# A change to a kernel

A Trainium2 kernel in raw Bass. Each change is traced through the code before it is run; then its result is given, and at the end why.

## The inputs

From the reference program:

~~~python
kernel_name = 'mk_conv_attn_hybrid_d4_conv_nhwc128_r4_fb3479'
~~~

The reference program's inputs, by name, type and shape:

~~~text
x: float32 [4, 16, 16, 32]
L0_conv_w_qkv: float32 [32, 96]
L0_conv_b_qkv: float32 [96]
L0_conv_w_dw: float32 [96, 1, 3, 3]
L0_conv_b_dw: float32 [96]
L0_conv_pconv_off_w: float32 [4, 8, 8, 3, 3]
L0_conv_w_off: float32 [4, 18, 32]
L0_conv_b_off: float32 [4, 18]
L0_conv_pconv_mask_w: float32 [8, 8, 3, 3]
L0_conv_w_mask: float32 [9, 32]
L0_conv_b_mask: float32 [9]
L0_conv_w_proj: float32 [32, 32]
L0_conv_b_proj: float32 [32]
L1_conv_reduction_kernel: float32 [32, 4]
L1_conv_attention_kernel: float32 [4, 4]
L1_conv_conv_kernels: float32 [4, 3, 3, 32, 32]
L1_conv_bias: float32 [4, 32]
L1_conv_bn_scale: float32 [32]
L1_conv_bn_bias: float32 [32]
L1_conv_bn_mean: float32 [32]
L1_conv_bn_var: float32 [32]
L2_attn_Wq: float32 [32, 32]
L2_attn_Wk: float32 [32, 32]
L2_attn_Wv: float32 [32, 32]
L2_ffn_router_w: float32 [32, 8]
L2_ffn_router_b: float32 [8]
L2_ffn_expert_w: float32 [8, 32, 32]
L2_ffn_expert_b: float32 [8, 32]
L3_attn_mask: bool [4, 1024]
L3_attn_wq_w: float32 [512, 32]
L3_attn_wq_b: float32 [512]
L3_attn_wk_w: float32 [512, 32]
L3_attn_wk_b: float32 [512]
L3_attn_wv_w: float32 [512, 32]
L3_attn_wv_b: float32 [512]
L3_attn_dense_w: float32 [32, 512]
L3_attn_dense_b: float32 [32]
L3_ffn_sigma: float32 [16]
L3_ffn_phi: float32 [1024, 16]
L3_ffn_M_u: float32 [4, 3, 32, 32]
L3_ffn_M_phi_plus: float32 [4, 16, 32, 32]
L3_ffn_M_phi_minus: float32 [4, 16, 32, 32]
L3_ffn_log_weights: float32 [4]
L3_ffn_gumbel: float32 [4]
~~~

## The kernel

This version passes the check below. Parts that the changes do not touch are left out, as marked.

~~~python
from contextlib import ExitStack
import concourse.bass as bass
from concourse import mybir
F32 = mybir.dt.float32
BF16 = mybir.dt.bfloat16
ALU = mybir.AluOpType
ACT = mybir.ActivationFunctionType
AX = mybir.AxisListType
P = 128
B, H, W, C = 4, 16, 16, 32
N = H * W
NH = N // P
T = B * NH
G, HC, K2 = 4, 8, 9
J = G * K2
NOFF = J * 2 + K2
KV = 2 * HC
SLOT = 4 * KV
HP, WP = H + 2, W + 2
E = 8
NHEAD, D = 16, 32
HG = NHEAD * D // P
NF = 16
KU = 3
NSC = 4
STU = 2 * NF * D + KU * D
DH = NHEAD * D
HCOLS = 2 * P + 2
ROUND = 1.5 * 2.0 ** 23
BANK = 512
CST = (("ident", P), ("bmask", B), ("base", NH * 2 * J), ("boff", NOFF), ("pidx", 2), ("cs", 2 * NH),
# ... lines 32 to 34 left out
FRONT = (("wqkv", 3 * P), ("wdw", 27), ("bqkv", 3), ("bdw", 3), ("select", P), ("bmask8", B))
AROUND = (0, 1, 2, 3, 5, 6, 7, 8)
PWK = 5 * HC + C
# ... lines 38 to 41 left out
XT = P + 1
LAGS = P + XT
PARITY = 2 * 3 * (P // 2)
TURN = (("cs_out", N), ("expand", NHEAD * D))
NPART = 3 * NHEAD
def width(block):
    return sum(n for _, n in block)
def columns(tensor, block):
    out, at = {}, 0
    for name, n in block:
        out[name] = tensor[:, at:at + n]
        at += n
    return out
class Steps:
    def __init__(self, semaphore, names):
        self.sem, self.names, self.said = semaphore, names.split(), 0
        assert len(set(self.names)) == len(self.names)
    def __getitem__(self, name):
        return self.names.index(name) + 1
    def step(self, name):
        assert self.names[self.said] == name, (self.names[self.said], name)
        self.said += 1
        return 1
def hybrid(nc, x_ch, cst_d, front_d, pw_d, l1_d, attk_d, l2_d, moe_d, moeb_d, l3w_d, l3b_d, l3_d, turn_d, sigma_d, stu_d, toep_d, parity_d, out, DBG=()):
    with ExitStack() as ctx:
        def sb(name, shape, dt=F32):
            return ctx.enter_context(nc.sbuf_tensor(name, shape, dt))
        def sem(name):
            return ctx.enter_context(nc.semaphore(name))
# ... lines 71 to 91 left out
        ident = c["ident"]
        identb = sb("identb", [P, P], BF16)
# ... lines 94 to 186 left out
        expandb, den_parts = late_b[:, 12288:12288 + DH], late_b[:, 12800:12800 + T * P]
        den_ch, oc = late[0:32, 6912:6912 + T * P], late[0:2 * D, 7936:7936 + T * P]
        den, den_p = late[:, 4096:4096 + T * NHEAD], late_b[:, 2 * 4224:2 * 4224 + T * NPART]
# ... lines 190 to 200 left out
        ps = ctx.enter_context(nc.psum_tensor("ps", [P, 8, BANK], F32))
        d_x, d_cst, d_front, d_pw, d_l1, d_l2, d_moe, d_l3, d_stu, d_toep, d_parity, d_late, d_out = (
            sem("loaded_" + n) for n in ("x", "cst", "front", "pw", "l1", "l2", "moe", "l3", "stu", "toep", "parity", "late", "out"))
        v0 = Steps(sem("vector_front"), "identb neg1 pos1 base stats moments eps xg comp0 comp1 "
                   + " ".join(f"q{t}" for t in range(K2)) + " s20 s21 s30 s31 "
                   + " ".join(f"k{t} v{t}" for t in range(K2))
                   + " pos gate clamp near0 near1 near index rest0 rest1 rest2 rest3 low0 low1 low2 low3"
                   + " away hat0a hat0 gate1 sigmoid maskx hatm w4")
# ... lines 209 to 224 left out
        def unit_steps(u):
            names = []
            if 4 <= u <= T:
                names += [f"mixed{u - 4}"]
            if u >= 3:
                names += [f"w4p{u - 3}"]
            if 2 <= u < T + 2:
                names += [f"{n}{u - 2}" for n in ("dots", "wdots", "logit", "peak")]
            if u >= T:
                names += [f"mixed{u - 3}"]
            return names
        v1 = Steps(sem("vector_units"), " ".join(n for u in range(T + 3) for n in unit_steps(u)) + " inv att")
        t2 = Steps(sem("tensor_conv"), "attT proj poolred katt conv x2T")
        a2 = Steps(sem("scalar_conv"), "attT poolred kexp y1")
        v2 = Steps(sem("vector_conv"), "x1 stats moments eps xpad pool poolbd kmax kneg kinv katt mix0 mix1 mix2 mix3"
                   " mixbd0 mixbd1 mixbd2 bmix bsum binv bcent bshift x2 x2t")
        LN = "sum cen sq var eps ln "
        STACK = "ph pr pl s1b s2b "
        v3 = Steps(sem("vector_attn"), LN + "kc score0 " + " ".join(f"score{b + 1} first{b} second{b} neg{b}" for b in range(B - 1))
                   + f" first{B - 1} second{B - 1} neg{B - 1} sinv pt1 pt3 ctx x3")
        a3 = Steps(sem("scalar_attn"), "lnT qc vt " + " ".join(f"exp{b} exp{B + b}" for b in range(B)) + " pt0 pt2")
        t3 = Steps(sem("tensor_attn"), "lnT qc kc vt score0 score1 score2 score3 pt0 pt1 pt2 pt3 pv")
        v4 = Steps(sem("vector_moe"), LN + STACK + "rlog rgt req reqlt rsum rank rmax rsub chosen esel esum einv gated y ynorm x4")
        a4 = Steps(sem("scalar_moe"), "pm pd s1a s2a experts rexp")
        t4 = Steps(sem("tensor_moe"), "st0 st1 experts")
        v5 = Steps(sem("vector_linear"), LN + "cs0 cs1 " + STACK
                   + " ".join(f"fk{t} vs{t}" for t in range(T)) + " fq0 fq1 fq2 fq3 ks1 kv1 fq4 fq5 fq6 fq7 ks3 ksb kv3 bias"
                   + " dc1 cos0 cos1 den0 den1 deneps inv dh dr dm ds dl dp1 "
                   + " ".join(f"qn{i}" for i in range(8)) + " oc0 oc1 x5")
        a5 = Steps(sem("scalar_linear"), "pm pd s1a s2a expand " + " ".join(f"ek{t} vc{t}" for t in range(T))
                   + " eq0 eq1 kv0 eq2 eq3 eq4 eq5 kv2 eq6 eq7 dc0 dp0")
        t5 = Steps(sem("tensor_linear"), "st0 st1 " + " ".join(f"k{t} v{t}" for t in range(T))
                   + " q0 q1 kv0 q2 q3 kv1 q4 q5 kv2 q6 q7 kv3 den0 den1 denT dp0 dp1 " + " ".join(f"ex{i}" for i in range(8))
                   + " out0 out1 fold")
        tw = Steps(sem("tensor_weights"), "wd sel")
        aw = Steps(sem("scalar_weights"), "mhi sel0 sel1 sel2 mbh wdw0 wdb0 wdw1 wdb1 wdw2 wdb2 wdw3 wdb3 lhi lb1 lbh mmid mbm lmid lbm mw2m mw2h lw2m lw2h shi smid")
        gw = Steps(sem("pool_weights"), "mres mbres lres lbres mlow mblow llow lblow sres slow")
        vz = Steps(sem("vector_select"), "z zmax zneg zinv soft zgt zeq zeqlt zadd rank hard diff w lenp length win wrow wcol wpick nwpick")
        az = Steps(sem("scalar_select"), "exp")
        v6 = Steps(sem("vector_stu"), LN + "ph pr pl s1b " + " ".join(f"vm{t}" for t in range(T)) + " ar1 x6a x6")
        a6 = Steps(sem("scalar_stu"), "x5p pm pd s1a " + " ".join(f"vp{t}" for t in range(T)) + " ar0")
        t6 = Steps(sem("tensor_stu"), "x5p st0 st1 " + " ".join(f"v{t}" for t in range(T)) + " out")
        block = ctx.enter_context(nc.Block())
        img = lambda ap: ap.rearrange("p (y x) -> p y x", y=H)
        qkvp = qkv_pad[:].rearrange("p (j y x) -> p j y x", j=3, y=HP)
        q_mid = q_flat[:, W + 1:W + 1 + N]
        q_st = q_stack.rearrange("p (s y x) -> p s y x", s=2, y=H)
        xp = x1_pad[:].rearrange("p (y x) -> p y x", y=HP)
        kvv = kv[:].rearrange("p (j n) -> p j n", j=2)
        tabv = table[:].rearrange("p (q r s k d) -> p q r s k d", q=2, r=3, s=B * G, k=4)
        ohv = onehot[:].rearrange("p (u q j n) -> p u q j n", u=2, q=2, j=J)
        ixb = indexb[:].rearrange("p (u j n) -> p u j n", u=2, j=J)
        gv = gath.rearrange("p (r s d) -> p r s d", r=2, s=NH * J)
        tok = lambda ap: ap.rearrange("p (t c) -> p t c", t=T)
        tokhb = lambda ap: ap.rearrange("p (h b c) -> p h b c", b=B, h=NH)
        vcv = vcs.rearrange("p (t g n) -> p t g n", t=T, g=HG)
        fqv = fq.rearrange("p (g h b n) -> p g h b n", g=HG, h=NH, b=B)
        mcv = mcs.rearrange("p (g b s e) -> p g b s e", g=HG, b=B, s=2)
        partv = parts.rearrange("p (t r c) -> p t r c", t=T, r=4)
        NV = T - 3
        tce = lambda ap: ap.rearrange("p (t c e) -> p t c e", e=E, c=C)
        EB = (3, 4, 5, 6, 7, 0)
        psb = [ps[:, i, :].bitcast(BF16) for i in range(2)]
        arv = ar_v.rearrange("p (i t e) -> p i t e", i=KU, t=T)
        AR_BANK = 4
        SELECTED = ((2, 0, NF * D), (3, NF * D, NF * D), (AR_BANK, 2 * NF * D, KU * D))
        WB = (0, 1, 6, 7)
        BROWS = slice(2 * C, 2 * C + 3)
        GRP = NH * J // 8
        def rep(ap, n):
            return ap.unsqueeze(len(ap.shape)).broadcast_to(list(ap.shape) + [n])
        groups = lambda u: ((u + 1) * J + 7) // 8
        EXP_AT = 6
        POOL_K, POOL_V = 6, 7
        def samples(u):
            return gv[:, u // NH % 2, u % NH * J:(u % NH + 1) * J, :].rearrange("p (g s) (k d) -> p g (s k) d", g=G, k=4)
        def keys_product(engine, u):
            q = q_tok[:, u * C:(u + 1) * C].rearrange("p (g d) -> p g d", g=G)
            return engine.tensor_tensor(out=prod_k.rearrange("p (g n d) -> p g n d", g=G, d=HC), in0=samples(u)[:, :, :, 0:HC],
                                        in1=q.unsqueeze(2).broadcast_to([P, G, 4 * K2, HC]), op=ALU.mult)
        def values_product(engine, u):
            w = w4p[:].rearrange("p (g n) -> p g n", g=G)
            return engine.tensor_tensor(out=prod_v.rearrange("p (g d n) -> p g d n", g=G, d=HC),
                                        in0=samples(u)[:, :, :, HC:KV].rearrange("p g n d -> p g d n"),
                                        in1=w.unsqueeze(2).broadcast_to([P, G, HC, 4 * K2]), op=ALU.mult)
        TB = (4, 5, 2, 3)
        IB = (0, 1, 6, 7)
        def shifted_queries(copy, r, s):
            tap = AROUND[4 * s + r]
            dy, dx = tap // 3 - 1, tap % 3 - 1
            rows, at = slice(r * C, (r + 1) * C), (dy + 1) * W + dx + 1
            cols = slice(max(0, -dx), W - max(0, dx))
            return copy(q_st[rows, s, :, cols], img(ps[rows, 7, at:at + N])[:, :, cols])
        def bias_hi(layer):
            return biasb[BROWS, 3072 * 2:3072 * 2 + 264] if layer == "m" else biasb[BROWS, 0:3 * DH]
        def bias_mid(layer):
            return biasb[BROWS, 3072 * 2 + 264:3072 * 2 + 528] if layer == "m" else biasb[BROWS, 3 * DH:6 * DH]
        def keys_sums(copy, hg):
            return copy(ks_sb[:, hg * 2 * B:(hg + 1) * 2 * B].rearrange("p (b s) -> p b s", b=B), ps[:, 4:8, 2 * P:HCOLS])
        def heads_products(copy, hg):
            acc = ps[:, 4:8, 0:2 * P].rearrange("p b (s r e) -> p b s r e", s=2, r=4)
            for r in range(4):
                rows = slice(r * D, (r + 1) * D)
                ins = copy(mcv[rows, hg], acc[rows, :, :, r, :])
            return ins
        @block.sync
        def _(sp):
# ... lines 332 to 346 left out
            sp.dma_start(parity, parity_d).then_inc(d_parity, 16)
            sp.wait_ge(t5.sem, t5["kv3"])
            sp.dma_start(toep, toep_d).then_inc(d_toep, 16)
            sp.wait_ge(v6.sem, v6["x6"])
# ... lines 351 to 353 left out
        def _(pool_e):
# ... lines 355 to 359 left out
            def power(out_ap, in_ap, exponent, name):
                nc.gpsimd.tensor_tensor(out=out_ap, in0=in_ap, in1=exponent, op=ALU.pow).then_inc(g0.sem, g0.step(name))
# ... lines 362 to 372 left out
            for u in range(max(POOL_K, POOL_V + 1)):
# ... lines 374 to 378 left out
                if 1 <= u <= POOL_V:
                    pool_e.wait_ge(v1.sem, v1[f"w4p{u - 1}"])
                    values_product(nc.gpsimd, u - 1).then_inc(s_pv, 1)
            def minus(out_ap, in_ap, part, name, after):
                steps, before = after
                pool_e.wait_ge(steps.sem, steps[before])
                nc.gpsimd.tensor_tensor(out=out_ap, in0=in_ap, in1=part, op=ALU.subtract).then_inc(gw.sem, gw.step(name))
            LROWS = slice(3 * C, P)
            pool_e.wait_ge(v2.sem, v2["eps"])
# ... lines 388 to 429 left out
        def _(act):
            act.dma_start(cst[:], cst_d).then_inc(d_cst, 16)
            def copy(out_ap, in_ap, steps, name, scale=1.0):
                nc.scalar.activation(out_ap, in_ap, ACT.Copy, scale=scale).then_inc(steps.sem, steps.step(name))
# ... lines 434 to 447 left out
            copy(q_tok[:].rearrange("p (b h c) -> p h b c", b=B, h=NH),
                 ps[:, 1, N:2 * N].rearrange("p (h b c) -> p h b c", h=NH, b=B), a0, "qtok", -HC ** -0.5)
            def tab(i, part):
                return tabv[:, i // 2, part, :, :, (i % 2) * HC:(i % 2 + 1) * HC]
            corner = lambda ap: ap.rearrange("p (k s d) -> p s k d", k=4, s=B * G)
# ... lines 453 to 459 left out
            def index_group(u, i):
                n = u * 9 + i
                act.wait_ge(s_bc, n + 1)
                if i == 0 and u >= 2:
                    act.wait_ge(s_oh, 2 * (u - 1))
                nc.scalar.activation(ixb[:, u % 2, 4 * i:4 * i + 4, :].rearrange("p j n -> p (j n)"),
                                     ps[:, IB[n % 4], :], ACT.Copy).then_inc(s_bce, 1)
            def sample_group(n):
                b, i = n // GRP, n % GRP
                act.wait_ge(s_gp, n + 1)
                if i in (0, 4) and b >= 2:
                    act.wait_ge(s_pv, (b - 2) * NH + 1 + (i > 0))
                nc.scalar.activation(gv[:, b % 2, 8 * i:8 * i + 8, :].rearrange("p s d -> p (s d)"),
                                     ps[:, 2 + n % 4, :], ACT.Copy).then_inc(s_ge, 1)
            def unit_exp(u):
                act.wait_ge(v1.sem, v1[f"peak{u}"])
                at = (u % NH * B + u // NH) * G
                for g in range(G):
                    ins = nc.scalar.activation(pexp[:, g * K2:(g + 1) * K2], logit[:, g * K2:(g + 1) * K2], ACT.Exp,
                                               scale=-1.0, bias=peak[:, g:g + 1], accum_out=psum_[:, at + g:at + g + 1])
                ins.then_inc(s_px, 1)
# ... lines 481 to 558 left out
            for b, h in ((b, h) for b in range(B) for h in range(NH)):
                t = h * B + b
                if h == 0:
                    act.wait_ge(v3.sem, v3[f"neg{b}"])
                keys = slice(0, P) if h == 0 else slice(P, 3 * P)
                nc.scalar.activation(pr[:, b, keys], sc[:, b, keys], ACT.Exp, bias=smax[:, t:t + 1],
                                     accum_out=ssum[:, t:t + 1]).then_inc(a3.sem, a3.step(f"exp{t}"))
# ... lines 566 to 568 left out
            def stacked(v, a, t, bias=True):
                act.wait_ge(v.sem, v["pr"])
                copy(partv[:, :, 1, :], tok(lsq), a, "pm")
                copy(partv[:, :, 3, :], partv[:, :, 0, :], a, "pd")
                act.wait_ge(t.sem, t["st0"])
                copy(stack1[:, 0:BANK], psb[0][:, 0:BANK], a, "s1a")
                if bias:
                    copy(stack2[0:2 * C, 0:BANK], psb[0][0:2 * C, 0:BANK], a, "s2a")
            stacked(v4, a4, t4)
            act.wait_ge(v4.sem, v4["rlog"])
# ... lines 579 to 582 left out
            copy(stu_w1, msel[:], aw, "shi")
            stacked(v5, a5, t5)
            copy(expandb[0:NPART, :], turns["expand"][0:NPART, :], a5, "expand")
            for t in range(T):
                h = t // B
                act.wait_ge(t5.sem, t5[f"k{t}"])
                nc.scalar.activation(fk[:, t * BANK:(t + 1) * BANK], ps[:, 2 * t % 8, :], ACT.Exp, bias=neg1[:])\
                    .then_inc(a5.sem, a5.step(f"ek{t}"))
                act.wait_ge(t5.sem, t5[f"v{t}"])
                copy(vcv[:, t, :, 0:P], ps[:, (2 * t + 1) % 8, :].rearrange("p (g n) -> p g n", g=HG), a5, f"vc{t}",
                     c["cs"][:, 2 * h:2 * h + 1])
            def act_copy(out_ap, in_ap):
                return nc.scalar.activation(out_ap, in_ap, ACT.Copy)
            for i in range(8):
                act.wait_ge(t5.sem, t5[f"q{i}"])
                nc.scalar.activation(fq[:, i * BANK:(i + 1) * BANK], ps[:, i % 4, :], ACT.Exp, bias=neg1[:])\
                    .then_inc(a5.sem, a5.step(f"eq{i}"))
                if i in (1, 5):
                    act.wait_ge(t5.sem, t5[f"kv{i // 2}"])
                    keys_sums(act_copy, i // 2)
                    heads_products(act_copy, i // 2).then_inc(a5.sem, a5.step(f"kv{i // 2}"))
            act.wait_ge(gw.sem, gw["sres"])
            copy(stu_w2, msel[:], aw, "smid")
            act.wait_ge(t5.sem, t5["den0"])
            copy(den_ch[:, 0:BANK], ps[0:32, 0, :], a5, "dc0")
            act.wait_ge(t5.sem, t5["dp0"])
            copy(den_parts[0:NPART, 0:BANK], psb[0][0:NPART, 0:BANK], a5, "dp0")
            act.wait_ge(t6.sem, t6["x5p"])
            copy(x5p, ps[:, 5, 0:N], a6, "x5p")
            stacked(v6, a6, t6, bias=False)
            for t in range(T):
                act.wait_ge(t6.sem, t6[f"v{t}"])
                copy(v_sum.rearrange("p (k t e) -> p k t e", k=NF, t=T)[:, :, t, :],
                     ps[:, 2 * (t % 3), :].rearrange("p (k e) -> p k e", k=NF), a6, f"vp{t}")
            copy(arv[:, :, 0:B, :], ps[:, 6, 0:B * KU * D].rearrange("p (b i e) -> p i b e", b=B, i=KU), a6, "ar0")
        @block.vector
        def _(dve):
            nv = nc.vector
            def layernorm(src, v, pool_step):
                X = tok(src)
                nv.reduce_sum(lsum[:], X, axis=AX.X).then_inc(v.sem, v.step("sum"))
                dve.wait_ge(v.sem, v["sum"])
# ... lines 625 to 635 left out
            def stacked(v, a, t, bias=True):
                dve.wait_ge(v.sem, v["ln"])
                nv.tensor_copy(partv[:, :, 0, :], tok(ln[:])).then_inc(v.sem, v.step("ph"))
                dve.wait_ge(v.sem, v["ph"])
                nv.tensor_tensor(out=tok(lsq), in0=tok(ln[:]), in1=partv[:, :, 0, :], op=ALU.subtract)\
                    .then_inc(v.sem, v.step("pr"))
                dve.wait_ge(a.sem, a["pm"])
                nv.tensor_tensor(out=partv[:, :, 2, :], in0=tok(lsq), in1=partv[:, :, 1, :], op=ALU.subtract)\
                    .then_inc(v.sem, v.step("pl"))
                dve.wait_ge(t.sem, t["st1"])
                nv.tensor_copy(stack1[:, BANK:], psb[1][:, 0:BANK]).then_inc(v.sem, v.step("s1b"))
                if bias:
                    nv.tensor_copy(stack2[0:2 * C, BANK:], psb[1][0:2 * C, 0:BANK]).then_inc(v.sem, v.step("s2b"))
            def moments_of(src, v):
                nv.bn_stats(stats[:], src).then_inc(v.sem, v.step("stats"))
                dve.wait_ge(v.sem, v["stats"])
                nv.bn_aggr(moments[:], stats[:]).then_inc(v.sem, v.step("moments"))
                dve.wait_ge(v.sem, v["moments"])
                nv.tensor_scalar(var_eps[:, 0:1], moments[:, 1:2], 1e-5, None, ALU.add).then_inc(v.sem, v.step("eps"))
            dve.wait_ge(d_cst, 16)
            nv.tensor_copy(identb[:], ident).then_inc(v0.sem, v0.step("identb"))
            nv.memset(neg1[:], -1.0).then_inc(v0.sem, v0.step("neg1"))
            nv.memset(pos1[:], 1.0).then_inc(v0.sem, v0.step("pos1"))
# ... lines 659 to 676 left out
            def tap_step(j, t, dst, name):
                win = qkvp[:, j, t // 3:t // 3 + H, t % 3:t % 3 + W]
                w = f["wdw"][:, j * K2 + t:j * K2 + t + 1]
                if t == 0:
                    nv.tensor_scalar(dst, win, w, f["bdw"][:, j:j + 1], ALU.mult, ALU.add)\
                        .then_inc(v0.sem, v0.step(name))
                else:
                    nv.scalar_tensor_tensor(out=dst, in0=win, scalar=w, in1=dst, op0=ALU.mult, op1=ALU.add)\
                        .then_inc(v0.sem, v0.step(name))
# ... lines 686 to 725 left out
            for i in range(4):
                dve.wait_ge(a0.sem, a0[f"high{i}"])
                nv.tensor_tensor(out=rst(i), in0=ps[:, TB[i], :].rearrange("p (k s d) -> p s k d", k=4, s=B * G),
                                 in1=tab(i, 0), op=ALU.subtract).then_inc(v0.sem, v0.step(f"rest{i}"))
            for i in range(4):
                dve.wait_ge(a0.sem, a0[f"mid{i}"])
                nv.tensor_tensor(out=tab(i, 2), in0=rst(i), in1=tab(i, 1), op=ALU.subtract)\
                    .then_inc(v0.sem, v0.step(f"low{i}"))
            def one_hots(u, half):
                js = slice(half * J // 2, (half + 1) * J // 2)
                dve.wait_ge(s_bce, 9 * u + (5 if half == 0 else 9))
                if u >= 2 and half == 0:
                    dve.wait_ge(s_un, u - 1)
                for q in range(2):
                    ins = nv.tensor_scalar(ohv[:, u % 2, q, js, :], ixb[:, u % 2, js, :], c["pidx"][:, q:q + 1],
                                           None, ALU.is_equal)
                ins.then_inc(s_oh, 1)
            def weights(u):
                dve.wait_ge(s_px, u + 1)
                nv.tensor_tensor(out=w4p[:].rearrange("p (n k) -> p n k", k=4),
                                 in0=w4[:, u * J * 4:(u + 1) * J * 4].rearrange("p (n k) -> p n k", k=4),
                                 in1=rep(pexp[:], 4), op=ALU.mult).then_inc(v1.sem, v1.step(f"w4p{u}"))
# ... lines 748 to 763 left out
            def attended(u):
                if u >= POOL_V:
                    dve.wait_ge(v1.sem, v1[f"w4p{u}"])
                    values_product(nv, u).then_inc(s_pv, 1)
                dve.wait_ge(s_pv, u + 1)
                b, h = u // NH, u % NH
                nv.reduce_sum(tokhb(att[:])[:, h, b, :], prod_v.rearrange("p (n k) -> p n k", k=4 * K2), axis=AX.X)\
                    .then_inc(v1.sem, v1.step(f"mixed{u}"))
            def attention(u):
                if 4 <= u <= T:
                    attended(u - 4)
                if u >= 3:
                    weights(u - 3)
                if 2 <= u < T + 2:
                    logits(u - 2)
                if u >= T:
                    attended(u - 3)
            for u in range(T):
                one_hots(u, 0)
                one_hots(u, 1)
                if u == 0:
                    nv.tensor_tensor(out=away, in0=pos, in1=near, op=ALU.subtract).then_inc(v0.sem, v0.step("away"))
                    dve.wait_ge(v0.sem, v0["away"])
                    nv.scalar_tensor_tensor(out=hat0, in0=away, scalar=-1.0, in1=away, op0=ALU.mult, op1=ALU.min).then_inc(v0.sem, v0.step("hat0a"))
# ... lines 788 to 792 left out
                    dve.wait_ge(v0.sem, v0["gate1"])
                    nv.reciprocal(gate_m[:], gate_m[:]).then_inc(v0.sem, v0.step("sigmoid"))
                    dve.wait_ge(v0.sem, v0["sigmoid"])
                    nv.tensor_copy(mask_x[:].rearrange("p (t g k) -> p t g k", t=T, g=G),
# ... lines 797 to 812 left out
                if u == 1:
                    dve.wait_ge(az.sem, az["exp"])
                    nv.reciprocal(zsum[:], zsum[:]).then_inc(vz.sem, vz.step("zinv"))
                    dve.wait_ge(vz.sem, vz["zinv"])
                    nv.tensor_scalar(soft[:], soft[:], zsum[:], None, ALU.mult).then_inc(vz.sem, vz.step("soft"))
# ... lines 818 to 832 left out
                    dve.wait_ge(vz.sem, vz["hard"])
                    nv.tensor_tensor(out=wsel[:], in0=hard[:], in1=soft[:], op=ALU.subtract).then_inc(vz.sem, vz.step("diff"))
                    dve.wait_ge(vz.sem, vz["diff"])
                    nv.tensor_tensor(out=wsel[:], in0=wsel[:], in1=soft[:], op=ALU.add).then_inc(vz.sem, vz.step("w"))
# ... lines 837 to 851 left out
            for u in range(T, T + 3):
                attention(u)
            nv.reciprocal(pinv[:], psum_[:]).then_inc(v1.sem, v1.step("inv"))
            dve.wait_ge(v1.sem, v1["inv"])
            nv.tensor_tensor(out=att[:].rearrange("p (n d) -> p n d", d=HC), in0=att[:].rearrange("p (n d) -> p n d", d=HC),
                             in1=rep(pinv[:], HC), op=ALU.mult).then_inc(v1.sem, v1.step("att"))
# ... lines 858 to 873 left out
            dve.wait_ge(a2.sem, a2["kexp"])
            nv.reciprocal(kinv[:], ksum_[:]).then_inc(v2.sem, v2.step("kinv"))
            dve.wait_ge(v2.sem, v2["kinv"])
            nv.tensor_scalar(katt[:], kexp[:], kinv[:], None, ALU.mult).then_inc(v2.sem, v2.step("katt"))
# ... lines 878 to 929 left out
            dve.wait_ge(a3.sem, a3[f"exp{T - 1}"])
            nv.reciprocal(sinv[:], ssum[:]).then_inc(v3.sem, v3.step("sinv"))
            for b in (1, 3):
                dve.wait_ge(t3.sem, t3[f"pt{b}"])
# ... lines 934 to 970 left out
            dve.wait_ge(v4.sem, v4["esum"])
            nv.reciprocal(rsum[:], rsum[:]).then_inc(v4.sem, v4.step("einv"))
            dve.wait_ge(v4.sem, v4["einv"])
            nv.tensor_tensor(out=tce(gated[:, 0:NV * E * C]),
# ... lines 975 to 987 left out
            for h in range(NH):
                nv.tensor_copy(vcs.rearrange("p (h n k) -> p h n k", h=NH, k=HCOLS)[:, h, :, 2 * P:],
                               c["cs"][:, 2 * h:2 * h + 2].unsqueeze(1).broadcast_to([P, B * HG, 2]))\
                    .then_inc(v5.sem, v5.step(f"cs{h}"))
            stacked(v5, a5, t5)
            for t in range(T):
                h = t // B
                blk = slice(t * BANK, (t + 1) * BANK)
                dve.wait_ge(a5.sem, a5[f"ek{t}"])
                nv.scalar_tensor_tensor(out=fk[:, blk], in0=fk[:, blk], scalar=1.0, in1=ps[:, 2 * t % 8, :],
                                        op0=ALU.min, op1=ALU.max).then_inc(v5.sem, v5.step(f"fk{t}"))
                dve.wait_ge(a5.sem, a5[f"vc{t}"])
                nv.tensor_scalar(vcv[:, t, :, P:2 * P], ps[:, (2 * t + 1) % 8, :].rearrange("p (g n) -> p g n", g=HG),
                                 c["cs"][:, 2 * h + 1:2 * h + 2], None, ALU.mult).then_inc(v5.sem, v5.step(f"vs{t}"))
            for i in range(8):
                blk = slice(i * BANK, (i + 1) * BANK)
                dve.wait_ge(a5.sem, a5[f"eq{i}"])
                nv.scalar_tensor_tensor(out=fq[:, blk], in0=fq[:, blk], scalar=1.0, in1=ps[:, i % 4, :],
                                        op0=ALU.min, op1=ALU.max).then_inc(v5.sem, v5.step(f"fq{i}"))
                if i in (3, 7):
                    dve.wait_ge(t5.sem, t5[f"kv{i // 2}"])
                    keys_sums(nv.tensor_copy, i // 2).then_inc(v5.sem, v5.step(f"ks{i // 2}"))
                if i == 3:
                    heads_products(nv.tensor_copy, 1).then_inc(v5.sem, v5.step("kv1"))
            dve.wait_ge(v5.sem, v5["ks3"])
            dve.wait_ge(a5.sem, a5["kv2"])
            nv.tensor_tensor(out=ks_bd.rearrange("p (g n h) -> p g n h", g=HG, h=NHEAD),
                             in0=rep(ks_sb[:].rearrange("p (g n) -> p g n", g=HG), NHEAD),
                             in1=c["headsel"].rearrange("p (g h) -> p g h", g=HG).unsqueeze(2)
                             .broadcast_to([P, HG, 2 * B, NHEAD]), op=ALU.mult).then_inc(v5.sem, v5.step("ksb"))
            heads_products(nv.tensor_copy, 3).then_inc(v5.sem, v5.step("kv3"))
            nv.tensor_tensor(out=tok(x4d), in0=tok(x4t), in1=p3["denseb"].unsqueeze(1).broadcast_to([P, T, D]),
                             op=ALU.add).then_inc(v5.sem, v5.step("bias"))
            dve.wait_ge(t5.sem, t5["den1"])
            nv.tensor_copy(den_ch[:, BANK:], ps[0:32, 1, :]).then_inc(v5.sem, v5.step("dc1"))
            dve.wait_ge(t5.sem, t5["denT"])
            dt = ps[:, 2, 0:T * 32].rearrange("p (h b s n) -> p h b s n", h=NH, b=B, s=2)
            dn = den.rearrange("p (h b n) -> p h b n", h=NH, b=B)
            for h in range(NH):
                nv.tensor_scalar(dn[:, h], dt[:, h, :, 0, :], c["cs"][:, 2 * h:2 * h + 1], None, ALU.mult)\
                    .then_inc(v5.sem, v5.step(f"cos{h}"))
            for h in range(NH):
                dve.wait_ge(v5.sem, v5[f"cos{h}"])
                nv.scalar_tensor_tensor(out=dn[:, h], in0=dt[:, h, :, 1, :], scalar=c["cs"][:, 2 * h + 1:2 * h + 2],
                                        in1=dn[:, h], op0=ALU.mult, op1=ALU.add).then_inc(v5.sem, v5.step(f"den{h}"))
            dve.wait_ge(v5.sem, v5["den1"])
            nv.tensor_scalar(den, den, 1e-5, None, ALU.add).then_inc(v5.sem, v5.step("deneps"))
            dve.wait_ge(v5.sem, v5["deneps"])
            nv.reciprocal(den, den).then_inc(v5.sem, v5.step("inv"))
            dve.wait_ge(v5.sem, v5["inv"])
            dv = den.rearrange("p (t n) -> p t n", t=T)
            dp = den_p.rearrange("p (t r n) -> p t r n", t=T, r=3)
            for part, name, less in ((0, "dh", "dr"), (1, "dm", "ds")):
                nv.tensor_copy(dp[:, :, part, :], dv).then_inc(v5.sem, v5.step(name))
                dve.wait_ge(v5.sem, v5[name])
                nv.tensor_tensor(out=dv, in0=dv, in1=dp[:, :, part, :], op=ALU.subtract).then_inc(v5.sem, v5.step(less))
                dve.wait_ge(v5.sem, v5[less])
            nv.tensor_copy(dp[:, :, 2, :], dv).then_inc(v5.sem, v5.step("dl"))
            dve.wait_ge(t5.sem, t5["dp1"])
            nv.tensor_copy(den_parts[0:NPART, BANK:], psb[1][0:NPART, 0:BANK]).then_inc(v5.sem, v5.step("dp1"))
            for i in range(8):
                half, hg = i // HG, i % HG
                q = fqv[:, hg, :, 2 * half:2 * half + 2, :].rearrange("p h b n -> p b h n")
                dve.wait_ge(t5.sem, t5[f"ex{i}"])
                nv.tensor_tensor(out=q, in0=q, in1=ps[:, EB[i % len(EB)], :].rearrange("p (b h n) -> p b h n", b=2, h=NH),
                                 op=ALU.mult).then_inc(v5.sem, v5.step(f"qn{i}"))
            halves = [slice(i * BANK, (i + 1) * BANK) for i in range(2)]
            dve.wait_ge(d_late, 32)
            for i, hs in enumerate(halves):
                dve.wait_ge(t5.sem, t5[f"out{i}"])
                nv.tensor_tensor(out=oc[:, hs].rearrange("p (b n) -> p b n", b=2),
                                 in0=ps[0:2 * D, 1 + i, :].rearrange("p (b n) -> p b n", b=2),
                                 in1=turns["cs_out"][0:2 * D, :].unsqueeze(1).broadcast_to([2 * D, 2, N]), op=ALU.mult)\
                    .then_inc(v5.sem, v5.step(f"oc{i}"))
            dve.wait_ge(t5.sem, t5["fold"])
            nv.tensor_tensor(out=x5t, in0=x4d, in1=ps[:, 0, 0:N], op=ALU.add).then_inc(v5.sem, v5.step("x5"))
            dve.wait_ge(v5.sem, v5["x5"])
# ... lines 1065 to 1074 left out
            for parity_of in range(2):
                cols = slice(parity_of * B * D, (parity_of + 1) * B * D)
                nv.scalar_tensor_tensor(out=x6t[:, cols], in0=ps[:, 4, cols], scalar=window[:, parity_of:parity_of + 1],
                                        in1=x5p[:, cols], op0=ALU.mult, op1=ALU.add)\
                    .then_inc(v6.sem, v6.step(("x6a", "x6")[parity_of]))
        @block.tensor
        def _(pe):
            def mm(out_ap, lhsT, rhs, start=True, stop=True):
                return nc.tensor.matmul(out_ap, lhsT, rhs, start=start, stop=stop)
            pe.wait_ge(d_pw, 16)
            for i in range(3):
# ... lines 1086 to 1112 left out
            def index_group(u, i):
                n = u * 9 + i
                if n >= 4:
                    pe.wait_ge(s_bce, n - 3)
                for q in range(4):
                    ins = mm(ps[:, IB[n % 4], q * P:(q + 1) * P],
                             index[:, u * J + 4 * i + q:u * J + 4 * i + q + 1].broadcast_to([P, P]), identb[:])
                ins.then_inc(s_bc, 1)
# ... lines 1121 to 1208 left out
            def turned(b):
                pe.wait_ge(a3.sem, a3[f"exp{B + b}"])
                for r in range(3):
                    ins = nc.tensor.transpose(ps[:, b, r * P:(r + 1) * P], prob[:, (b * 3 + r) * P:(b * 3 + r + 1) * P],
                                              ident)
                ins.then_inc(t3.sem, t3.step(f"pt{b}"))
            def mixed_values(b):
                pe.wait_ge(*((v3.sem, v3[f"pt{b}"]) if b % 2 else (a3.sem, a3[f"pt{b}"])))
                blk = lambda r: prob_t[:, (b * 3 + r) * P:(b * 3 + r + 1) * P]
                vals = lambda h: vt[:, h * P + b * C:h * P + (b + 1) * C]
                first, second = (ps[:, 4, (h * B + b) * C:(h * B + b + 1) * C] for h in range(NH))
                mm(first, blk(0), vals(0))
                mm(second, blk(1), vals(0), stop=False)
                return mm(second, blk(2), vals(1), start=False)
# ... lines 1223 to 1228 left out
            def stacked(v, a, t, bias=True, tiles=range(T)):
                pe.wait_ge(v.sem, v["pl"])
                pe.wait_ge(a.sem, a["pd"])
                for i, tile in enumerate(tiles):
                    ins = nc.tensor.transpose(psb[i // 4][:, i % 4 * P:(i % 4 + 1) * P],
                                              parts[:, tile * P:(tile + 1) * P], identb[:])
                    if i % 4 == 3:
                        ins.then_inc(t.sem, t.step(f"st{i // 4}"))
                pe.wait_ge(a.sem, a["s2a" if bias else "s1a"])
                pe.wait_ge(v.sem, v["s2b" if bias else "s1b"])
            def two_passes(out_ap, first, second, tokens_first=True):
                (l0, r0), (l1_, r1) = first, second
                nc.tensor.matmul(out_ap, l0, r0, start=True, stop=False)
                return nc.tensor.matmul(out_ap, l1_, r1, start=False, stop=True)
            BK = 2 * C + 3
            stacked(v4, a4, t4)
# ... lines 1245 to 1250 left out
            ins.then_inc(t4.sem, t4.step("experts"))
            stacked(v5, a5, t5)
            pe.wait_ge(aw.sem, aw["lw2h"])
            pe.wait_ge(gw.sem, gw["llow"])
            for t in range(T):
# ... lines 1256 to 1258 left out
                for j, name, bank in ((1, "k", 2 * t % 8), (2, "v", (2 * t + 1) % 8)):
                    w = slice(j * DH, (j + 1) * DH)
                    two_passes(ps[:, bank, :], (stack1[:, ts], w1[:, w]), (stack2[0:BK, ts], w2[0:BK, w]))\
                        .then_inc(t5.sem, t5.step(f"{name}{t}"))
            for hg in range(HG):
                w = slice(hg * P, (hg + 1) * P)
                for half in range(2):
                    i, ts = 2 * hg + half, slice(half * BANK, (half + 1) * BANK)
                    if i >= 4:
                        pe.wait_ge(v5.sem, v5[f"fq{i - 4}"])
                    elif half == 0:
                        pe.wait_ge(v5.sem, v5[f"vs{4 + hg}"])
                    two_passes(ps[:, i % 4, :], (w1[:, w], stack1[:, ts]), (w2[0:BK, w], stack2[0:BK, ts]))\
                        .then_inc(t5.sem, t5.step(f"q{i}"))
                if hg == 0:
                    pe.wait_ge(v5.sem, v5[f"vs{T - 1}"])
                elif hg % 2:
                    pe.wait_ge(a5.sem, a5[f"kv{hg - 1}"])
                else:
                    pe.wait_ge(v5.sem, v5[f"kv{hg - 1}"])
                for b in range(B):
                    for h in range(NH):
                        t = h * B + b
                        ins = mm(ps[:, 4 + b, 0:HCOLS], fk[:, t * BANK + hg * P:t * BANK + (hg + 1) * P], vcv[:, t, hg, :],
                                 start=h == 0, stop=h == NH - 1)
                ins.then_inc(t5.sem, t5.step(f"kv{hg}"))
            pe.wait_ge(v5.sem, v5["ksb"])
            for b in range(B):
                for hg in range(HG):
                    ins = mm(ps[0:32, b // 2, b % 2 * N:(b % 2 + 1) * N], ks_bd[:, (hg * B + b) * 32:(hg * B + b + 1) * 32],
                             fqv[:, hg, :, b, :], start=hg == 0, stop=hg == HG - 1)
                if b % 2:
                    ins.then_inc(t5.sem, t5.step(f"den{b // 2}"))
            pe.wait_ge(a5.sem, a5["dc0"])
            pe.wait_ge(v5.sem, v5["dc1"])
            for b in range(B):
                for h in range(NH):
                    at, t = (b * NH + h) * P, h * B + b
                    ins = nc.tensor.transpose(ps[:, 2, t * 32:(t + 1) * 32], den_ch[:, at:at + P], ident[0:32, 0:32])
            ins.then_inc(t5.sem, t5.step("denT"))
            pe.wait_ge(v5.sem, v5["dl"])
            for i in range(T):
                t = i % NH * B + i // NH
                ins = nc.tensor.transpose(psb[i // 4][0:NPART, i % 4 * P:(i % 4 + 1) * P],
                                          den_p[:, t * NPART:(t + 1) * NPART], identb[:])
                if i % 4 == 3:
                    ins.then_inc(t5.sem, t5.step(f"dp{i // 4}"))
            pe.wait_ge(a5.sem, a5["expand"])
            def expand(i):
                half, hg = i // HG, i % HG
                if hg == 0:
                    pe.wait_ge(*((a5.sem, a5["dp0"]) if half == 0 else (v5.sem, v5["dp1"])))
                if i >= len(EB):
                    pe.wait_ge(v5.sem, v5[f"qn{i - len(EB)}"])
                mm(ps[:, EB[i % len(EB)], :], expandb[0:NPART, hg * P:(hg + 1) * P],
                   den_parts[0:NPART, half * BANK:(half + 1) * BANK]).then_inc(t5.sem, t5.step(f"ex{i}"))
            def output(i):
                half, hg = i // HG, i % HG
                pe.wait_ge(v5.sem, v5[f"qn{i}"])
                if i == 0:
                    pe.wait_ge(v5.sem, v5["kv3"])
                for b in (2 * half, 2 * half + 1):
                    n = hg * B + b
                    ins = mm(ps[0:2 * D, 1 + half, b % 2 * N:(b % 2 + 1) * N], mcs[:, n * 2 * D:(n + 1) * 2 * D],
                             fqv[:, hg, :, b, :], start=hg == 0 and b % 2 == 0, stop=hg == HG - 1 and b % 2 == 1)
                if hg == HG - 1:
                    ins.then_inc(t5.sem, t5.step(f"out{half}"))
            for i in range(len(EB)):
                expand(i)
            for i in range(8):
                if i < 8 - len(EB):
                    expand(len(EB) + i)
                output(i)
            for b in range(B):
                if b % 2 == 0:
                    pe.wait_ge(v5.sem, v5[f"oc{b // 2}"])
                for h in range(NH):
                    ins = mm(ps[:, 0, (h * B + b) * D:(h * B + b + 1) * D], oc[:, (b * NH + h) * P:(b * NH + h + 1) * P],
                             c["fold"][0:2 * D, :])
            ins.then_inc(t5.sem, t5.step("fold"))
            pe.wait_ge(v5.sem, v5["x5"])
            pe.wait_ge(d_parity, 16)
            for r in range(2):
                for h in range(NH):
                    at = r * (PARITY // 2) + (1 - h) * (P // 2)
                    ins = mm(ps[:, 5, r * P:(r + 1) * P], parity[:, at:at + P], x5t[:, h * P:(h + 1) * P],
                             start=r == 0 and h == 0, stop=r == 1 and h == 1)
            ins.then_inc(t6.sem, t6.step("x5p"))
# ... lines 1347 to 1363 left out
            EVEN, ODD, BOTH = slice(0, P), slice(P, 2 * P), slice(0, 2 * P)
            def add(to, lags, values, **kw):
                return mm(ps[:, 4, to], lags, values, **{"start": False, "stop": False, **kw})
            for k in range(NF):
                at = k * LAGS
                add(BOTH, toep[:, at:at + P], v_sum[:, k * N:(k + 1) * N], start=k == 0)
                add(ODD, toep[:, at + P + 1:at + LAGS], v_diff[:, k * N:k * N + P])
                add(EVEN, toep[:, at + P:at + LAGS - 1], v_diff[:, k * N + P:(k + 1) * N])
            at, taps = NF * LAGS, [ar_v[:, i * N:(i + 1) * N] for i in range(KU)]
            shift = toep[:, at:at + P]
            add(BOTH, ident, taps[0])
            add(ODD, ident, taps[1][:, EVEN])
            add(EVEN, shift, taps[1][:, ODD])
            ins = add(BOTH, shift, taps[2], stop=True)
            ins.then_inc(t6.sem, t6.step("out"))
def kernel(**inputs):
# ... lines 1380 to 1384 left out
    def pack(block, parts):
        return np.concatenate([np.asarray(parts[n], f32).reshape(-1, w) for n, w in block], axis=1)
    def rows(v, n=P):
        return np.broadcast_to(np.asarray(v, f32).reshape(1, -1), (n, np.size(v)))
    def images(v):
        v = np.asarray(v).reshape(C, -1)
        return np.concatenate([v] * B, axis=0)
    def diagonal(w):
        out = np.zeros((P, P), w.dtype)
        for b in range(B):
            out[b * C:(b + 1) * C, b * C:(b + 1) * C] = w
        return out
# ... lines 1397 to 1450 left out
    def stack(v):
        return np.concatenate([v] * 4, 0)
# ... lines 1453 to 1456 left out
    l3 = pack(L3, {"dense": a["L3_attn_dense_w"].T.reshape(HG, P, D).transpose(1, 0, 2).reshape(P, -1),
                   "denseb": rows(a["L3_attn_dense_b"]),
                   "wv": np.tile(a["L3_attn_wv_w"].reshape(HG, P, 1, C).transpose(1, 0, 2, 3), (1, 1, 4, 1)).reshape(P, -1),
                   "bv": np.repeat(a["L3_attn_wv_b"].reshape(HG, P).T, 3, 1)})
    angle = (1.57 * np.arange(N, dtype=f32) / N).astype(f32)
    turn_rows = lambda n: np.concatenate([np.tile(np.cos(angle), (n, 1)), np.tile(np.sin(angle), (n, 1)),
                                          np.zeros((P - 2 * n, N), f32)], 0)
    ex = np.zeros((P, DH), f32)
# ... lines 1465 to 1483 left out
    for name, v in host.items():
        v = np.ascontiguousarray(v, dtype=f32)
        arrays[f"in_{name}"] = v
        args.append(nc.dram_tensor(f"in_{name}", v.shape, F32, kind="ExternalInput").ap())
    args.append(nc.dram_tensor("out_x", (P, T * C), F32, kind="ExternalOutput").ap())
# ... lines 1489 to 1493 left out
~~~

## The check

Each version is built for the chip and then run in the instruction-level simulator with its race detector on. The run must end, and the outputs must be finite and agree with the reference within bounds. A version can fail by a data race, a semaphore race, a deadlock, NaN or inf, wrong values, a read of memory that it has not written, or a refusal by the build. The simulator fills memory that was never written with NaN and refuses most reads of bytes that still belong to an earlier tile.

## Change 1, to the kernel above

~~~diff
--- before.py
+++ after.py
@@ -249,13 +249,14 @@
         t4 = Steps(sem("tensor_moe"), "st0 st1 experts")
         v5 = Steps(sem("vector_linear"), LN + "cs0 cs1 " + STACK
                    + " ".join(f"fk{t} vs{t}" for t in range(T)) + " fq0 fq1 fq2 fq3 ks1 kv1 fq4 fq5 fq6 fq7 ks3 ksb kv3 bias"
-                   + " dc1 cos0 cos1 den0 den1 deneps inv dh dr dm ds dl dp1 "
+                   + " "
+                   + " ".join(f"cos{i}0 cos{i}1 den{i}0 den{i}1 inv{i} dh{i} dr{i} dm{i} ds{i} dl{i}" for i in range(2)) + " "
                    + " ".join(f"qn{i}" for i in range(8)) + " oc0 oc1 x5")
         a5 = Steps(sem("scalar_linear"), "pm pd s1a s2a expand " + " ".join(f"ek{t} vc{t}" for t in range(T))
-                   + " eq0 eq1 kv0 eq2 eq3 eq4 eq5 kv2 eq6 eq7 dc0 dp0")
+                   + " eq0 eq1 kv0 eq2 eq3 eq4 eq5 kv2 eq6 eq7 dc0 dc1 dp0 dp1")
         t5 = Steps(sem("tensor_linear"), "st0 st1 " + " ".join(f"k{t} v{t}" for t in range(T))
-                   + " q0 q1 kv0 q2 q3 kv1 q4 q5 kv2 q6 q7 kv3 den0 den1 denT dp0 dp1 " + " ".join(f"ex{i}" for i in range(8))
-                   + " out0 out1 fold")
+                   + " q0 q1 kv0 q2 q3 kv1 q4 q5 kv2 q6 q7 kv3 den0 denT0 den1 denT1 dp0 "
+                   + "ex0 ex1 ex2 ex3 dp1 ex4 ex5 ex6 out0 ex7 out1 fold")
         tw = Steps(sem("tensor_weights"), "wd sel")
         aw = Steps(sem("scalar_weights"), "mhi sel0 sel1 sel2 mbh wdw0 wdb0 wdw1 wdb1 wdw2 wdb2 wdw3 wdb3 lhi lb1 lbh mmid mbm lmid lbm mw2m mw2h lw2m lw2h shi smid")
         gw = Steps(sem("pool_weights"), "mres mbres lres lbres mlow mblow llow lblow sres slow")
@@ -283,6 +284,7 @@
         partv = parts.rearrange("p (t r c) -> p t r c", t=T, r=4)
         NV = T - 3
         tce = lambda ap: ap.rearrange("p (t c e) -> p t c e", e=E, c=C)
+        DB = (2, 7)
         EB = (3, 4, 5, 6, 7, 0)
         psb = [ps[:, i, :].bitcast(BF16) for i in range(2)]
         arv = ar_v.rearrange("p (i t e) -> p i t e", i=KU, t=T)
@@ -603,10 +605,12 @@
                     heads_products(act_copy, i // 2).then_inc(a5.sem, a5.step(f"kv{i // 2}"))
             act.wait_ge(gw.sem, gw["sres"])
             copy(stu_w2, msel[:], aw, "smid")
-            act.wait_ge(t5.sem, t5["den0"])
-            copy(den_ch[:, 0:BANK], ps[0:32, 0, :], a5, "dc0")
-            act.wait_ge(t5.sem, t5["dp0"])
-            copy(den_parts[0:NPART, 0:BANK], psb[0][0:NPART, 0:BANK], a5, "dp0")
+            for half in range(2):
+                act.wait_ge(t5.sem, t5[f"den{half}"])
+                copy(den_ch[:, half * BANK:(half + 1) * BANK], ps[0:32, half, :], a5, f"dc{half}")
+            for half in range(2):
+                act.wait_ge(t5.sem, t5[f"dp{half}"])
+                copy(den_parts[0:NPART, half * BANK:(half + 1) * BANK], psb[0][0:NPART, 0:BANK], a5, f"dp{half}")
             act.wait_ge(t6.sem, t6["x5p"])
             copy(x5p, ps[:, 5, 0:N], a6, "x5p")
             stacked(v6, a6, t6, bias=False)
@@ -1018,33 +1022,29 @@
             heads_products(nv.tensor_copy, 3).then_inc(v5.sem, v5.step("kv3"))
             nv.tensor_tensor(out=tok(x4d), in0=tok(x4t), in1=p3["denseb"].unsqueeze(1).broadcast_to([P, T, D]),
                              op=ALU.add).then_inc(v5.sem, v5.step("bias"))
-            dve.wait_ge(t5.sem, t5["den1"])
-            nv.tensor_copy(den_ch[:, BANK:], ps[0:32, 1, :]).then_inc(v5.sem, v5.step("dc1"))
-            dve.wait_ge(t5.sem, t5["denT"])
-            dt = ps[:, 2, 0:T * 32].rearrange("p (h b s n) -> p h b s n", h=NH, b=B, s=2)
-            dn = den.rearrange("p (h b n) -> p h b n", h=NH, b=B)
-            for h in range(NH):
-                nv.tensor_scalar(dn[:, h], dt[:, h, :, 0, :], c["cs"][:, 2 * h:2 * h + 1], None, ALU.mult)\
-                    .then_inc(v5.sem, v5.step(f"cos{h}"))
-            for h in range(NH):
-                dve.wait_ge(v5.sem, v5[f"cos{h}"])
-                nv.scalar_tensor_tensor(out=dn[:, h], in0=dt[:, h, :, 1, :], scalar=c["cs"][:, 2 * h + 1:2 * h + 2],
-                                        in1=dn[:, h], op0=ALU.mult, op1=ALU.add).then_inc(v5.sem, v5.step(f"den{h}"))
-            dve.wait_ge(v5.sem, v5["den1"])
-            nv.tensor_scalar(den, den, 1e-5, None, ALU.add).then_inc(v5.sem, v5.step("deneps"))
-            dve.wait_ge(v5.sem, v5["deneps"])
-            nv.reciprocal(den, den).then_inc(v5.sem, v5.step("inv"))
-            dve.wait_ge(v5.sem, v5["inv"])
-            dv = den.rearrange("p (t n) -> p t n", t=T)
-            dp = den_p.rearrange("p (t r n) -> p t r n", t=T, r=3)
-            for part, name, less in ((0, "dh", "dr"), (1, "dm", "ds")):
-                nv.tensor_copy(dp[:, :, part, :], dv).then_inc(v5.sem, v5.step(name))
-                dve.wait_ge(v5.sem, v5[name])
-                nv.tensor_tensor(out=dv, in0=dv, in1=dp[:, :, part, :], op=ALU.subtract).then_inc(v5.sem, v5.step(less))
-                dve.wait_ge(v5.sem, v5[less])
-            nv.tensor_copy(dp[:, :, 2, :], dv).then_inc(v5.sem, v5.step("dl"))
-            dve.wait_ge(t5.sem, t5["dp1"])
-            nv.tensor_copy(den_parts[0:NPART, BANK:], psb[1][0:NPART, 0:BANK]).then_inc(v5.sem, v5.step("dp1"))
+            for half in range(2):
+                dv = den[:, half * 4 * NHEAD:(half + 1) * 4 * NHEAD].rearrange("p (t n) -> p t n", t=4)
+                dn = dv.rearrange("p (b h) n -> p b h n", h=NH)
+                dp = den_p[:, half * 4 * NPART:(half + 1) * 4 * NPART].rearrange("p (t r n) -> p t r n", t=4, r=3)
+                dt = ps[:, DB[half], 0:4 * 2 * NHEAD].rearrange("p (b h s n) -> p b h s n", b=2, h=NH, s=2)
+                dve.wait_ge(t5.sem, t5[f"denT{half}"])
+                for h in range(NH):
+                    nv.tensor_scalar(dn[:, :, h, :], dt[:, :, h, 0, :], c["cs"][:, 2 * h:2 * h + 1], 1e-5, ALU.mult, ALU.add)\
+                        .then_inc(v5.sem, v5.step(f"cos{half}{h}"))
+                for h in range(NH):
+                    dve.wait_ge(v5.sem, v5[f"cos{half}{h}"])
+                    nv.scalar_tensor_tensor(out=dn[:, :, h, :], in0=dt[:, :, h, 1, :], scalar=c["cs"][:, 2 * h + 1:2 * h + 2],
+                                            in1=dn[:, :, h, :], op0=ALU.mult, op1=ALU.add)\
+                        .then_inc(v5.sem, v5.step(f"den{half}{h}"))
+                dve.wait_ge(v5.sem, v5[f"den{half}1"])
+                nv.reciprocal(dv, dv).then_inc(v5.sem, v5.step(f"inv{half}"))
+                dve.wait_ge(v5.sem, v5[f"inv{half}"])
+                for part, name, less in ((0, f"dh{half}", f"dr{half}"), (1, f"dm{half}", f"ds{half}")):
+                    nv.tensor_copy(dp[:, :, part, :], dv).then_inc(v5.sem, v5.step(name))
+                    dve.wait_ge(v5.sem, v5[name])
+                    nv.tensor_tensor(out=dv, in0=dv, in1=dp[:, :, part, :], op=ALU.subtract).then_inc(v5.sem, v5.step(less))
+                    dve.wait_ge(v5.sem, v5[less])
+                nv.tensor_copy(dp[:, :, 2, :], dv).then_inc(v5.sem, v5.step(f"dl{half}"))
             for i in range(8):
                 half, hg = i // HG, i % HG
                 q = fqv[:, hg, :, 2 * half:2 * half + 2, :].rearrange("p h b n -> p b h n")
@@ -1283,31 +1283,35 @@
                                  start=h == 0, stop=h == NH - 1)
                 ins.then_inc(t5.sem, t5.step(f"kv{hg}"))
             pe.wait_ge(v5.sem, v5["ksb"])
+            def to_tokens(half):
+                pe.wait_ge(a5.sem, a5[f"dc{half}"])
+                for i in range(4):
+                    at = (4 * half + i) * P
+                    ins = nc.tensor.transpose(ps[:, DB[half], i * 32:(i + 1) * 32], den_ch[:, at:at + P], ident[0:32, 0:32])
+                ins.then_inc(t5.sem, t5.step(f"denT{half}"))
+            def to_rows(half):
+                pe.wait_ge(v5.sem, v5[f"dl{half}"])
+                if half:
+                    pe.wait_ge(a5.sem, a5["dp0"])
+                for i in range(4):
+                    t = 4 * half + i
+                    ins = nc.tensor.transpose(psb[0][0:NPART, i * P:(i + 1) * P], den_p[:, t * NPART:(t + 1) * NPART], identb[:])
+                ins.then_inc(t5.sem, t5.step(f"dp{half}"))
             for b in range(B):
+                if b == 3:
+                    to_tokens(0)
                 for hg in range(HG):
                     ins = mm(ps[0:32, b // 2, b % 2 * N:(b % 2 + 1) * N], ks_bd[:, (hg * B + b) * 32:(hg * B + b + 1) * 32],
                              fqv[:, hg, :, b, :], start=hg == 0, stop=hg == HG - 1)
                 if b % 2:
                     ins.then_inc(t5.sem, t5.step(f"den{b // 2}"))
-            pe.wait_ge(a5.sem, a5["dc0"])
-            pe.wait_ge(v5.sem, v5["dc1"])
-            for b in range(B):
-                for h in range(NH):
-                    at, t = (b * NH + h) * P, h * B + b
-                    ins = nc.tensor.transpose(ps[:, 2, t * 32:(t + 1) * 32], den_ch[:, at:at + P], ident[0:32, 0:32])
-            ins.then_inc(t5.sem, t5.step("denT"))
-            pe.wait_ge(v5.sem, v5["dl"])
-            for i in range(T):
-                t = i % NH * B + i // NH
-                ins = nc.tensor.transpose(psb[i // 4][0:NPART, i % 4 * P:(i % 4 + 1) * P],
-                                          den_p[:, t * NPART:(t + 1) * NPART], identb[:])
-                if i % 4 == 3:
-                    ins.then_inc(t5.sem, t5.step(f"dp{i // 4}"))
+            to_tokens(1)
+            to_rows(0)
             pe.wait_ge(a5.sem, a5["expand"])
             def expand(i):
                 half, hg = i // HG, i % HG
                 if hg == 0:
-                    pe.wait_ge(*((a5.sem, a5["dp0"]) if half == 0 else (v5.sem, v5["dp1"])))
+                    pe.wait_ge(a5.sem, a5[f"dp{half}"])
                 if i >= len(EB):
                     pe.wait_ge(v5.sem, v5[f"qn{i - len(EB)}"])
                 mm(ps[:, EB[i % len(EB)], :], expandb[0:NPART, hg * P:(hg + 1) * P],
@@ -1323,11 +1327,15 @@
                              fqv[:, hg, :, b, :], start=hg == 0 and b % 2 == 0, stop=hg == HG - 1 and b % 2 == 1)
                 if hg == HG - 1:
                     ins.then_inc(t5.sem, t5.step(f"out{half}"))
-            for i in range(len(EB)):
+            for i in range(HG):
                 expand(i)
-            for i in range(8):
-                if i < 8 - len(EB):
-                    expand(len(EB) + i)
+            to_rows(1)
+            output(0)
+            for i in range(HG, 2 * HG):
+                expand(i)
+                if i < 2 * HG - 1:
+                    output(i - HG + 1)
+            for i in range(HG, 2 * HG):
                 output(i)
             for b in range(B):
                 if b % 2 == 0:
~~~

### Trace

1. The diff, hunk by hunk.
   - Names: v5 loses `dc1`, `deneps`, `dp1` and gains two sets of `cos/den/inv/dh/dr/dm/ds/dl`. a5 gains `dc1` and `dp1`. t5 is reordered with `denT0 denT1` and interleaved `ex`/`out`.
   - `DB = (2, 7)` names two PSUM banks for the transposed denominators.
   - Scalar: copies both halves of `den_ch` (banks 0, 1) and both halves of `den_parts` (both from bank 0).
   - Vector: the denominator chain runs per half on `den`, `den_p` and bank `DB[half]`, with 1e-5 folded into the first product.
   - Tensor: `to_tokens` (banks 2, 7) and `to_rows` (bank 0) are new. `to_tokens(0)` sits before b = 3, and expands and outputs are interleaved.

2. Do the declared step orders match the issue orders? Tensor issues den0 (b=1), denT0 (at b=3), den1, denT1, dp0, ex0..ex3, dp1, output(0), ex4, output(1), ex5, output(2), ex6, output(3) giving out0, ex7, then outputs 4..7 giving out1. The t5 string reads `den0 denT0 den1 denT1 dp0 ex0 ex1 ex2 ex3 dp1 ex4 ex5 ex6 out0 ex7 out1`, which agrees. Scalar issues dc0, dc1, dp0, dp1, as a5 says. Vector per half issues cos0, cos1, den0, den1, inv, dh, dr, dm, ds, dl, as v5 says. The `assert` in `step` does not fire.

3. Can the engines wait in a circle? Tensor needs dc0 before denT0; Scalar issues dc0 after den0, already posted at b=1. Next, dc1 needs den1, and denT1 needs dc1. For dp0, dl0 needs denT0 only. ex0..ex3 need dp0. dp1 needs dl1, which needs denT1. Vector reaches qn0 after dl1, and ex0 is already issued; output(0) waits for qn0. ex6 waits `qn0`, ex7 waits `qn1`; output(3) waits qn3, whose ex3 is earlier. No cycle.

4. Do the new layouts line up? `den_ch` column block `(4*half+i)*P` is sample 2*half + i//2, token half i%2. `dt` is read as `(b h s n)` with b=2, h=2, s=2, n=16: 4*32 = 128 columns, and the slice is `0:4 * 2 * NHEAD` = 128. `dv` has t = 4 entries viewed as `(b h)`. `to_rows` turns t = 4*half + i into columns i*P of bank 0, so `den_parts` is in (b, h) order. The old code stored (h, b) and reordered with `t = i % NH * B + i // NH`; the result is the same order. Adding 1e-5 before the second product is the same sum up to rounding.

5. Bank 0: who hands it over? den0 is copied by dc0; dp0 waits `dl0`, which follows denT0, which waited dc0. dp1 waits `a5["dp0"]` explicitly. ex5 writes bank 0 after expand(4) waited `a5["dp1"]`. Each reuse of the bank is closed.

6. Bank 1: out0 is accumulated from output(0) on. Its last reader is Scalar's dc1, and `to_tokens(1)` waits `a5[f"dc{half}"]` earlier on the tensor queue. Closed. `to_tokens(0)` lies between two accumulation groups in bank 1, but b=2 has ended its group at hg=3, and the transposes go to bank 2.

7. Bank 2: q6 was its last user. Vector's fq6 reads it, then fq7, ks3 and ksb follow in v5, and Tensor waits `v5["ksb"]` before any of this. The first transposes into bank 2 are therefore safe. Output half 1 writes bank 2 long after dl0.

8. Bank 7: what was there? The kv3 group writes `ps[:, 4 + b, 0:HCOLS]`, so b=3 is bank 7. Its readers on Vector are `keys_sums(nv.tensor_copy, 3)`, which is ks3 on columns 256..257, and `heads_products(nv.tensor_copy, 3)`, which is kv3. The latter reads `ps[:, 4:8, 0:2 * P]`: for r=0 partitions 0..31, columns 0..31 and 128..159; for r=3 partitions 96..127, columns 96..127 and 224..255. So bank 7, columns 0..127, is read in all four quadrants. In v5 the order is ks3, ksb, kv3: ksb is posted before kv3 is done.

9. What does Tensor hold when `to_tokens(1)` writes `ps[:, 7, 0:128]`? Its waits are `v5["ksb"]`, `a5["dc0"]` and `a5["dc1"]`. ksb is one step short of kv3. dc0 and dc1 are Scalar copies that wait on `t5["den0"]` and `t5["den1"]`; those matmuls depend on ksb, not kv3. Scalar's last printed waits before them (`kv2`, `q6` and `q7` from Tensor, `gw["sres"]`) name no v5 step past ksb either; the Pool lines behind `sres` are left out.

10. What supplied the order before? The old tensor code had `pe.wait_ge(v5.sem, v5["dc1"])`, and dc1 came after kv3 and bias in v5. Expand into bank 7 came after `dl`, also after kv3. The diff moves dc1 to Scalar, so that wait on v5 is gone. The next v5 wait is `v5["dl0"]` in `to_rows(0)`, issued after `to_tokens(1)`. The explicit `v5["kv3"]` wait remains only in output(0), later still.

11. So four Vector reads of bank 7 and four Tensor transposes into the same columns and partitions have no ordering path. In time the transposes come after sixteen den matmuls and two Scalar copies, so the reads often finish first, but timing is no order. The Trainium skill's PSUM page states that engines touching the same bank and quadrant at once raise a collision, and that a semaphore must guard it.

12. Remaining places, briefly. ex0..ex3 on banks 3..6 follow dl0, hence kv3. ex4 on bank 7 follows dl1. ex6 on bank 3 waits qn0. `den` is now written while the b=3 matmuls read `ks_bd`; the definition of `ks_bd` is left out, so overlap cannot be judged.

13. Weighing: names, waits and layouts hold, with no hang. The open fault is the denT1 transposes into bank 7 against the kv3 reads, unordered on every schedule as far as the printed waits go. The forecast is a data race on that bank reported by the detector, with little room for a pass unless a left-out line supplies the order.

Verdict before the run: it fails with a data race (chance of passing: 8 in 100).

### Result

The version failed with a data race.

~~~text
PsumBankConflict: PSUM bank conflict (core 0): PE WRITE(ps) and the earlier DVE READ(ps) both use PSUM bank 7, partitions 0-31, and nothing orders them: the earlier instruction is DVE instruction #294 and engine PE is only synchronized with DVE instructions through #293.
Prior Instruction I-1216 : DVE TensorCopy out=[dt.float32@indexb_set+2304:[[4608, 32], [1, 256]]] in=[dt.float32@ps_set+2048:[[4096, 32], [512, 4], [128, 2], [1, 32]]] 
Current Instruction I-3788 :  PE Matmult wait:S[scalar_linear]>=33 out=[dt.float32@ps_set+3584:[[4096, 128], [1, 32]]] in=[dt.float32@cst_set:[[577, 32], [1, 32]], dt.float32@onehot_set+7424:[[9216, 32], [1, 128]]] start_tensor_calc=True stop_tensor_calc=True is_transpose=True tile_size=(32, 128) tile_position=(0, 0) 
~~~

## Trying a fix

Steps 8 to 11 found this fault. DVE #294, I-1216, is the first kv3 copy from bank 7; PE, synchronized through #293 (ksb), issues `denT1` transpose I-3788 there after `scalar_linear`>=33 (dc1). `to_tokens(1)` must wait for kv3; `to_tokens(0)` writes bank 2 and need not.

~~~diff
--- before.py
+++ after.py
@@ -1286,4 +1286,6 @@
             def to_tokens(half):
                 pe.wait_ge(a5.sem, a5[f"dc{half}"])
+                if half:
+                    pe.wait_ge(v5.sem, v5["kv3"])
                 for i in range(4):
                     at = (4 * half + i) * P
~~~

The kv3 increment sits on the last of the four copies, so all bank 7 reads finish before the first denT1 transpose. Vector reaches kv3 after t5 kv3 and a5 kv2, both earlier than denT1, so no circle arises. The remaining risk is SBUF: `den` is written while b=3 matmuls read `ks_bd`, whose place is left out. The other PSUM handovers hold as printed, so a pass is likely. Chance of passing: 88 in 100.

The patched version passed the check.

The run confirms that one wait gives the order that the check found missing; the patched version was not run on a chip. It cures the fault. Given up is only the overlap of the `denT1` transposes with the `kv3` copies. The forecast's open risk, `den` written while b=3 matmuls read `ks_bd`, drew no report, though the place of `ks_bd` stays unprinted. I-1216 is the r = 0 copy and reads banks 4 to 7.

## Why change 1 failed

The rule comes from the skill's PSUM page: a TensorE write and a VectorE read are kept apart by bank and quadrant, and a wait ordered after the read does that: on the reader's own step, on a later step of the same engine, or through a chain of waits. Before the change, Tensor's `v5["dc1"]` covered `kv3`, and the `denT` transposes went to bank 2 only. The `kv3` increment sits on the last of four copies and VectorE is strict FIFO, so one wait covers all four. A chip run with bad timing would have been harmed.

The trace in hindsight. Steps 8 to 10 decided it, and they hold.

Step 9 could not see the left-out Pool lines behind `sres`; the message settles that they gave no order.

To carry over. When a copy moves to another engine and the consumer's wait moves with it, list which earlier steps of the old engine that wait also covered, and check each against the memory that the consumer touches after its new wait, PSUM by bank and quadrant.
